# A change to a kernel

A Trainium2 kernel in Tile for eight cores. Each change is traced through the code before it is run; then its result is given, and at the end why.

## The inputs

From the reference program:

~~~python
kernel_name = 'mk_adaln_d1_jaxref_r8_bd6605'
~~~

The reference program's inputs, by name, type and shape, before any split over the cores:

~~~text
L0_attn_x: bfloat16 [1, 1024, 512]
L0_attn_in_proj_w: bfloat16 [18560, 512]
L0_attn_conv_w: bfloat16 [10240, 1, 4]
L0_attn_conv_b: bfloat16 [10240]
L0_attn_dt_bias: bfloat16 [128]
L0_attn_A_log: bfloat16 [128]
L0_attn_D: bfloat16 [128]
L0_attn_norm_w: bfloat16 [8192]
L0_attn_out_proj_w: bfloat16 [512, 8192]
L0_ffn_weight: bfloat16 [512, 512]
L0_ffn_bias: bfloat16 [512]
L0_c: bfloat16 [1, 512]
L0_wmod: bfloat16 [512, 3072]
~~~

## The kernel

This version passes the check below. Lines that stand in the diff are not repeated here, as marked.

~~~python
from concourse import mybir
import concourse.bass as bass
BF = mybir.dt.bfloat16
F32 = mybir.dt.float32
ALU = mybir.AluOpType
AF = mybir.ActivationFunctionType
S = 1024
HID = 512
NCH = 8
CL = 128
HPC = 16
GROUPS = [list(range(8))]
PE_CONV = (6, 7, 8, 9)
G0 = 5
PE_CONV1 = (7,)
def input_shard_spec():
    ax = ("core_a", "core_b", "hbm")
    return {
        "L0_attn_dt_bias": (ax,),
        "L0_attn_A_log": (ax,),
        "L0_attn_D": (ax,),
        "L0_attn_norm_w": (ax,),
# ... lines 23 to 43 stand in the diff
    x = ins["L0_attn_x"]
    w_in = ins["L0_attn_in_proj_w"]
    conv_w = ins["L0_attn_conv_w"]
# ... lines 47 to 53 stand in the diff
    with (
        tc.sbuf_pool(name="const", bufs=1) as cp,
        tc.sbuf_pool(name="work", bufs=2) as wp,
        tc.psum_pool(name="ps", bufs=2) as pp,
    ):
        def after(inst, first):
            tc.add_manual_dep(inst.ins, first.ins.name, mybir.DependencyInfo(mybir.DependencyClass.Sync, mybir.DependencyReason.DATA), reason="load behind the gather")
        xo = cp.tile([128, HID], BF, name="xo")
        SY.dma_start(out=xo[:], in_=x[0, bass.ds(pid * 128, 128), :])
        cT = cp.tile([128, 4], BF, name="cT")
        A.dma_start(out=cT[:], in_=ins["L0_c"].rearrange("o (k p) -> p (o k)", p=128))
        wm = cp.tile([128, 4, 384], BF, name="wm")
        A.dma_start(out=wm[:], in_=wmod.rearrange("(k p) c -> p k c", p=128))
        wraw = cp.tile([128, 18, HID], BF, name="wraw")
        wdt = cp.tile([16, HID], BF, name="wdt")
        SY.dma_start(out=wraw[:, 0, :], in_=w_in[bass.ds(pid * 128 + 16384, 128), :])
        SY.dma_start(out=wraw[:, 1, :], in_=w_in[bass.ds(pid * 128 + 17408, 128), :])
        SY.dma_start(out=wdt[:], in_=w_in[bass.ds(pid * 16 + 18432, 16), :])
        for i in range(2):
            SY.dma_start(out=wraw[:, 2 + 4 * i:6 + 4 * i, :], in_=w_in[bass.ds(pid * 1024 + (8192 + 512 * i), 512), :].rearrange("(t p) d -> p t d", p=128))
        ident = cp.tile([128, 128], BF, name="ident")
        P.memset(ident[:], 1.0)
        P.affine_select(out=ident[:], in_=ident[:], pattern=[[1, 128]], compare_op=ALU.is_equal, fill=0.0, base=0, channel_multiplier=-1)
        mhalf = cp.tile([128, 8], F32, name="mhalf")
        V.memset(mhalf[:], -0.5)
        epst = cp.tile([128, 1], F32, name="epst")
        V.memset(epst[:], 1e-5)
        ones = cp.tile([128, 128], BF, name="ones")
        V.memset(ones[:], 1.0)
        A.preload_act_table_set("natural_log_exp_and_others")
        cw = cp.tile([128, 10, 4], BF, name="cw")
        cb = cp.tile([128, 10], BF, name="cb")
        dtb = cp.tile([128, HPC], BF, name="dtb")
        alog = cp.tile([128, HPC], BF, name="alog")
        P.dma_start(out=cw[:, 0:1, :], in_=conv_w[bass.ds(pid * 128 + 8192, 128), :, :].rearrange("p a k -> p a k"))
        P.dma_start(out=cw[:, 1:2, :], in_=conv_w[bass.ds(pid * 128 + 9216, 128), :, :].rearrange("p a k -> p a k"))
        P.dma_start(out=cw[:, 2:10, :], in_=conv_w[bass.ds(pid * 1024, 1024), :, :].rearrange("(t p) a k -> p t (a k)", p=128))
        SY.dma_start(out=dtb[:], in_=ins["L0_attn_dt_bias"][:].unsqueeze(0).broadcast_to([128, HPC]))
        SY.dma_start(out=alog[:], in_=ins["L0_attn_A_log"][:].unsqueeze(0).broadcast_to([128, HPC]))
        tri = cp.tile([128, 128], BF, name="tri")
        P.memset(tri[:], 1.0)
        P.affine_select(out=tri[:], in_=tri[:], pattern=[[1, 128]], compare_op=ALU.is_ge, fill=0.0, base=0, channel_multiplier=-1)
        ut = cp.tile([128, 128], BF, name="ut")
        P.memset(ut[:], 1.0)
        P.affine_select(out=ut[:], in_=ut[:], pattern=[[-1, 128]], compare_op=ALU.is_gt, fill=0.0, base=0, channel_multiplier=1)
        halo = cp.tile([128, 10, 4], BF, name="halo")
        P.memset(halo[:], 0.0)
        wT = cp.tile([128, 4, 18, 128], BF, name="wT")
        hT = cp.tile([128, NCH, 4, CL], BF, name="hT")
        modv = cp.tile([128, 8, 3], F32, name="modv")
        mod = modv[:].rearrange("p r c -> p (r c)")
        evac = [0]
        def w_tile(t, tag="tp", dve=False):
            tp = pp.tile([128, 512], BF, name="tp", tag=tag)
            for k in range(4):
                T.transpose(tp[:, k * 128:(k + 1) * 128], wraw[:, t, k * 128:(k + 1) * 128], ident[:])
            evac[0] += 1
            if dve or evac[0] % 2:
# ... lines 112 to 118 stand in the diff
            V.bn_aggr(mv1[:], st1[:])
            ce = cp.tile([128, 4], F32, name="ce")
            A.activation(ce[:], cT[:], AF.Exp, scale=-1.0)
            lnv = cp.tile([128, 1], F32, name="lnv")
            A.activation(lnv[:], mv1[:, 1:2], AF.Ln, bias=epst[:])
            rs1 = cp.tile([128, 1], F32, name="rs1")
            A.activation(rs1[:], lnv[:], AF.Exp, scale=-0.5)
            csf = cp.tile([128, 4], F32, name="csf")
            V.tensor_scalar(ce[:], ce[:], 1.0, None, ALU.add)
            V.reciprocal(ce[:], ce[:])
            V.tensor_tensor(csf[:], cT[:], ce[:], ALU.mult)
            cs = cp.tile([128, 4, 2], BF, name="cs")
            V.tensor_copy(cs[:, :, 0], csf[:])
            V.tensor_tensor(cs[:, :, 1], csf[:], cs[:, :, 0], ALU.subtract)
            xn1 = cp.tile([128, HID], BF, name="xn1")
            V.tensor_scalar(xn1[:], xo[:], mv1[:, 0:1], rs1[:], ALU.subtract, ALU.mult)
            with tc.collective(replica_groups=GROUPS, shared_outs=[hT[:], modv[:]], sems=2) as cc:
                tp = pp.tile([128, 512], BF, name="tp", tag="tp")
                for k in range(4):
                    T.transpose(tp[:, k * 128:(k + 1) * 128], xn1[:, k * 128:(k + 1) * 128], ident[:])
                hs = cp.tile([128, 4, CL], BF, name="hs")
                hcopy = V.tensor_copy(hs[:].rearrange("p k t -> p (k t)"), tp[:])
                inc = cc.remote_dma_broadcast_einops(hT[:], hs[:], remote_sem=cc.sems[1], repeat="R p k t -> S p R k t")
                cc.wait_inc(cc.sems[1], inc, acquire=[hT[:]])
# ... lines 143 to 154 stand in the diff
            dd = cp.tile([128, 8], BF, name="dd")
            dv = ins["L0_attn_D"][:].rearrange("(t two) -> two t", two=2)
            for i in range(2):
                after(SY.dma_start(out=dd[i * 64:(i + 1) * 64, :], in_=dv[i:i + 1, :].broadcast_to([64, 8])), hcopy)
            woraw = cp.tile([128, 4, 1024], BF, name="woraw")
            after(SY.dma_start(out=woraw[:], in_=w_out.rearrange("(t p) i -> p t i", p=128)), hcopy)
            nw = cp.tile([128, 8], BF, name="nw")
            after(SY.dma_start(out=nw[:], in_=ins["L0_attn_norm_w"][:].rearrange("(t p) -> p t", p=128)), hcopy)
            for i in range(2):
                after(SY.dma_start(out=wraw[:, 10 + 4 * i:14 + 4 * i, :], in_=w_in[bass.ds(pid * 1024 + 512 * i, 512), :].rearrange("(t p) d -> p t d", p=128)), hcopy)
            wfraw = cp.tile([128, 4, HID], BF, name="wfraw")
            after(SY.dma_start(out=wfraw[:], in_=ins["L0_ffn_weight"].rearrange("(t p) i -> p t i", p=128)), hcopy)
            fbias = cp.tile([128, 4], BF, name="fbias")
            after(SY.dma_start(out=fbias[:], in_=ins["L0_ffn_bias"][:].rearrange("(t p) -> p t", p=128)), hcopy)
            xown = [cp.tile([16 * G0, HID], BF, name="xown0"), cp.tile([128 - 16 * G0, HID], BF, name="xown1")]
            for z in range(NCH):
                g_, zz = (0, z) if z < G0 else (1, z - G0)
                after(SY.dma_start(out=xown[g_][16 * zz:16 * zz + 16, :], in_=x[0, bass.ds(pid * 16 + 128 * z, 16), :]), hcopy)
            for t in range(2):
                w_tile(t)
            wdT = cp.tile([128, 4, 16], BF, name="wdT")
            tp = pp.tile([128, 512], BF, name="tp", tag="tp")
            for k in range(4):
                T.transpose(tp[:, k * 16:(k + 1) * 16], wdt[:, k * 128:(k + 1) * 128], ident[0:16, 0:16])
            V.tensor_copy(wdT[:].rearrange("p k c -> p (k c)"), tp[:, 0:64])
            eal = cp.tile([128, HPC], F32, name="eal")
            for t in range(2, 10):
                w_tile(t, ("dp", "tp")[t % 2])
                if t == 3:
                    A.activation(eal[:], alog[:], AF.Exp)
            V.tensor_scalar(mod[:, 4:8], mod[:, 4:8], 1.0, None, ALU.add)
            for k in range(4):
                V.tensor_scalar(hT[:, 0:4, k, :], hT[:, 0:4, k, :], mod[:, 4 + k:5 + k], mod[:, k:k + 1], ALU.mult, ALU.add)
            for k in range(4):
                if k < 2:
                    mod_done = V.tensor_scalar(hT[:, 4:8, k, :], hT[:, 4:8, k, :], mod[:, 4 + k:5 + k], mod[:, k:k + 1], ALU.mult, ALU.add)
                else:
                    A.activation(hT[:, 4:8, k, :], hT[:, 4:8, k, :], AF.Identity, scale=mod[:, 4 + k:5 + k], bias=mod[:, k:k + 1])
# ... lines 193 to 200 stand in the diff
            A.activation(za[:], zt[:], AF.Abs)
            A.activation(za[:], za[:], AF.Exp, scale=-1.0)
            A.activation(za[:], za[:], AF.Ln, bias=1.0)
            dt = cp.tile([128, NCH, HPC], F32, name="dt")
            V.scalar_tensor_tensor(dt[:], zt[:], 0.0, za[:], ALU.max, ALU.add)
# ... lines 206 to 234 stand in the diff
            if hf == 0:
                V.tensor_copy(halo[:, t, :], u[:, 512:516])
            return u
        def conv_dve(t, u):
            pr = wp.tile([128, 4, 512], BF, name="pr", bufs=1)
            for q in range(4):
# ... lines 241 to 247 stand in the diff
            for q in range(4):
                T.matmul(ps[:], lhsT=dgw[:, PE_CONV.index(t), q, :], rhs=u[:, 1 + q:513 + q], start=(q == 0), stop=(q == 3))
# ... lines 250 to 446 stand in the diff
                    for o in range(4):
                        T.transpose(tp[:, o * 128:(o + 1) * 128], wfraw[:, o, i * 128:(i + 1) * 128], ident[:])
                    A.copy(wfT[:, i, :], tp[:])
            def ffn_bias():
                sbs = cp.tile([128, 4, 2], BF, name="sbs")
                V.tensor_copy(sbs[:, :, 0], mod[:, 12:16])
                V.tensor_tensor(sbs[:, :, 1], mod[:, 12:16], sbs[:, :, 0], ALU.subtract)
# ... lines 454 to 461 stand in the diff
                V.tensor_tensor(gbb[:], gg[:, 1, :], fbias[:], ALU.mult)
                V.tensor_tensor(gbb[:], gbb[:], bsum[:], ALU.add)
# ... lines 464 to 505 stand in the diff
            def finish(i, z0, G, cc):
                M = 16 * G
                fo = (fin, fin1)[i]
                fp = pp.tile([M, 512], F32, name="fp", tag="yp")
                T.matmul(fp[:], lhsT=ones[:, 0:M], rhs=diagb[:].rearrange("p o c -> p (o c)"), start=True, stop=False)
                acc = pp.tile([M, 512], F32, name="acc", tag="ip")
                T.matmul(acc[:], lhsT=ident[0:M, 0:M], rhs=xown[i][:], start=True, stop=False)
                for zz in range(G):
                    T.matmul(acc[:], lhsT=sel[:, 80 - 16 * zz:80 - 16 * zz + M], rhs=recv[:, z0 + zz, :], start=False, stop=(zz == G - 1))
                st2 = wp.tile([M, 6], F32, name="st2")
                mv2 = wp.tile([M, 2], F32, name="mv2")
                V.bn_stats(st2[:], acc[:])
                V.bn_aggr(mv2[:], st2[:])
                lv2 = wp.tile([M, 1], F32, name="lv2")
                rs2 = wp.tile([M, 1], F32, name="rs2")
                A.activation(lv2[:], mv2[:, 1:2], AF.Ln, bias=epst[0:M, :])
                A.activation(rs2[:], lv2[:], AF.Exp, scale=-0.5)
                x2 = wp.tile([M, HID], F32, name="x2", tag=("x2", "pr")[i], bufs=1)
                xn2 = wp.tile([M, HID], BF, name="xn2", tag=("xn2", "u")[i], bufs=(1, 6)[i])
                V.tensor_scalar(xn2[:], acc[:], mv2[:, 0:1], rs2[:], ALU.subtract, ALU.mult)
                A.copy(x2[:], acc[:])
                h2 = wp.tile([128, 4, M], BF, name="h2", tag=("h2", "u")[i], bufs=(1, 6)[i])
                tp = pp.tile([128, 4, M], BF, name="tp", tag="tp")
                for k in range(4):
                    T.transpose(tp[:, k, :], xn2[:, k * 128:(k + 1) * 128], ident[0:M, 0:M])
                V.tensor_copy(h2[:], tp[:])
                for k in range(4):
                    T.matmul(fp[:], lhsT=h2[:, k, :], rhs=wfT[:, k, :], start=False, stop=(k == 3))
                res = wp.tile([M, HID], BF, name="res", tag=("res", "u")[i], bufs=(1, 6)[i])
                V.tensor_tensor(res[:], fp[:], x2[:], ALU.add)
                inc = cc.remote_dma_broadcast_einops(fo[:], res[:], remote_sem=cc.sems[2 * i + 1], repeat="R p f -> S p R f")
                cc.wait_inc(cc.sems[2 * i + 1], inc, acquire=[fo[:]])
                for zz in range(G):
                    q = (SY, A)[zz % 2] if i == 1 else SY
# ... lines 540 to 559 stand in the diff
~~~

## The check

Each version is built for the chip and then run in the instruction-level simulator with its race detector on. The run must end, and the outputs must be finite and agree with the reference within bounds. A version can fail by a data race, a semaphore race, a deadlock, NaN or inf, wrong values, a read of memory that it has not written, or a refusal by the build. The simulator fills memory that was never written with NaN and refuses most reads of bytes that still belong to an earlier tile. Tile gives a tile its slot at its first write; tiles of one tag take their slots in the order in which the code first writes them, while other ready work may be reordered; a deadlock over slots is found when the kernel is built.

## Change 1, to the kernel above

~~~diff
--- before.py
+++ after.py
@@ -23,21 +23,6 @@
         "L0_attn_out_proj_w": (None, ax),
         "L0_wmod": (None, ax),
     }
-class _Group:
-    def __init__(self, tc):
-        self.tc = tc
-        self.last = {}
-    def chain(self, key, inst):
-        self.mm(key, inst, True)
-    def mm(self, key, inst, first):
-        if first and key in self.last:
-            self.tc.add_manual_dep(
-                inst.ins,
-                self.last[key],
-                mybir.DependencyInfo(mybir.DependencyClass.NoSync, mybir.DependencyReason.SCHED_ONLY),
-                reason="psum group order",
-            )
-        self.last[key] = inst.ins.name
 def kernel(tc, ins, outs):
     nc = tc.nc
     out = outs[0]
@@ -47,7 +32,6 @@
     conv_b = ins["L0_attn_conv_b"]
     w_out = ins["L0_attn_out_proj_w"]
     wmod = ins["L0_wmod"]
-    grp = _Group(tc)
     V, A, P, T, SY = nc.vector, nc.scalar, nc.gpsimd, nc.tensor, nc.sync
     ACT_ENG, DVE_ENG = mybir.EngineType.Activation, mybir.EngineType.DVE
     pid = nc.partition_id()
@@ -112,7 +96,7 @@
                 V.tensor_copy(wT[:, :, t, :], tp[:].rearrange("p (k e) -> p k e", k=4))
             else:
                 A.copy(wT[:, :, t, :], tp[:].rearrange("p (k e) -> p k e", k=4))
-        with tc.manual_schedule(engines={ACT_ENG, DVE_ENG, mybir.EngineType.SP, mybir.EngineType.PE}):
+        with tc.manual_schedule(engines={ACT_ENG, DVE_ENG, mybir.EngineType.SP, mybir.EngineType.PE, mybir.EngineType.Pool}):
             st1 = cp.tile([128, 6], F32, name="st1")
             mv1 = cp.tile([128, 2], F32, name="mv1")
             V.bn_stats(st1[:], xo[:])
@@ -143,12 +127,17 @@
                 mps = pp.tile([128, 3, 2], F32, name="mps", tag="yp")
                 for v in range(3):
                     for k in range(4):
-                        m = T.matmul(mps[:, v, :], lhsT=wm[:, k, v * 128:(v + 1) * 128], rhs=cs[:, k, :], start=(k == 0), stop=(k == 3))
-                        grp.mm("mps", m, k == 0)
+                        T.matmul(mps[:, v, :], lhsT=wm[:, k, v * 128:(v + 1) * 128], rhs=cs[:, k, :], start=(k == 0), stop=(k == 3))
                 mown = cp.tile([128, 3], F32, name="mown")
                 V.tensor_reduce(mown[:], mps[:], axis=mybir.AxisListType.X, op=ALU.add)
                 inc = cc.remote_dma_broadcast_einops(modv[:], mown[:], remote_sem=cc.sems[0], repeat="R p v -> S p R v")
                 cc.wait_inc(cc.sems[0], inc, acquire=[modv[:]])
+            cwf = cp.tile([128, 10, 4], F32, name="cwf")
+            P.tensor_copy(cwf[:], cw[:])
+            dgw = cp.tile([128, len(PE_CONV), 4, 128], BF, name="dgw")
+            for n, t in enumerate(PE_CONV):
+                for q in range(4):
+                    P.tensor_scalar(dgw[:, n, q, :], ident[:], cwf[:, t, q:q + 1], None, ALU.mult)
             after(SY.dma_start(out=cb[:, 0:1], in_=conv_b[bass.ds(pid * 128 + 8192, 128)].rearrange("(p a) -> p a", a=1)), hcopy)
             SY.dma_start(out=cb[:, 1:2], in_=conv_b[bass.ds(pid * 128 + 9216, 128)].rearrange("(p a) -> p a", a=1))
             SY.dma_start(out=cb[:, 2:10], in_=conv_b[bass.ds(pid * 1024, 1024)].rearrange("(t p) -> p t", p=128))
@@ -193,8 +182,7 @@
             dps = pp.tile([128, NCH, HPC], F32, name="dps", tag="yp")
             for z in range(NCH):
                 for k in range(4):
-                    m = T.matmul(dps[:, z, :], lhsT=hT[:, z, k, :], rhs=wdT[:, k, :], start=(k == 0), stop=(k == 3))
-                    grp.mm("dps", m, k == 0)
+                    T.matmul(dps[:, z, :], lhsT=hT[:, z, k, :], rhs=wdT[:, k, :], start=(k == 0), stop=(k == 3))
             zt = cp.tile([128, NCH, HPC], F32, name="zt")
             V.tensor_tensor(zt[:], dps[:], dtb[:].unsqueeze(1).broadcast_to([128, NCH, HPC]), ALU.add)
             za = cp.tile([128, NCH, HPC], F32, name="za")
@@ -206,29 +194,18 @@
             V.tensor_scalar(dt[:], dt[:], 100.0, 0.0, ALU.min, ALU.max)
             av = cp.tile([128, NCH, HPC], BF, name="av")
             V.scalar_tensor_tensor(av[:], dt[:], -1.0, eal[:].unsqueeze(1).broadcast_to([128, NCH, HPC]), ALU.mult, ALU.mult)
-        sps = pp.tile([128, 3, 128], F32, name="sps", tag="yp")
-        for i, l in enumerate((ut, tri, ones)):
-            m = T.matmul(sps[:, i, :], lhsT=l[:], rhs=av[:].rearrange("p z h -> p (z h)"), start=True, stop=True)
-            grp.mm("sps", m, True)
         dec = cp.tile([128, 3, NCH, HPC], F32, name="dec")
-        cwf = cp.tile([128, 10, 4], F32, name="cwf")
-        dgw = cp.tile([128, len(PE_CONV), 4, 128], BF, name="dgw")
-        with tc.issue_after(mod_done.ins):
-            V.tensor_copy(cwf[:], cw[:])
         cbf = cp.tile([128, 10], F32, name="cbf")
         xs = cp.tile([128, 10, S], BF, name="xs")
         sg = cp.tile([128, 8, S], BF, name="sg")
-        last_mm = [None]
-        last_conv = [None]
         def in_proj_mm(t, hf):
             ps = pp.tile([128, 4, CL], F32, name="ips", tag="ip")
             for k in range(4):
-                last_mm[0] = T.matmul(ps[:], lhsT=wT[:, k, t, :], rhs=hT[:, 4 * hf:4 * hf + 4, k, :], start=(k == 0), stop=(k == 3))
+                T.matmul(ps[:], lhsT=wT[:, k, t, :], rhs=hT[:, 4 * hf:4 * hf + 4, k, :], start=(k == 0), stop=(k == 3))
             return ps[:].rearrange("p a b -> p (a b)")
-        def gate(j, hf):
-            A.activation(sg[:, j, hf * 512:(hf + 1) * 512], in_proj_mm(10 + j, hf), AF.Silu)
-        def conv_u(t, hf):
-            ps = in_proj_mm(t, hf)
+        def gate(j, hf, ps):
+            A.activation(sg[:, j, hf * 512:(hf + 1) * 512], ps, AF.Silu)
+        def conv_u(t, hf, ps):
             u = wp.tile([128, 516], BF, name="u", bufs=6)
             V.tensor_copy(u[:, 0:4], halo[:, t, :])
             A.copy(u[:, 4:516], ps)
@@ -241,7 +218,7 @@
                 V.tensor_scalar(pr[:, q, :], u[:, 1 + q:513 + q], cwf[:, t, q:q + 1], None, ALU.mult)
             V.tensor_tensor(pr[:, 0:2, :], pr[:, 0:2, :], pr[:, 2:4, :], ALU.add)
             co = wp.tile([128, 512], BF, name="co", bufs=6)
-            last_conv[0] = V.tensor_tensor(co[:], pr[:, 0, :], pr[:, 1, :], ALU.add)
+            V.tensor_tensor(co[:], pr[:, 0, :], pr[:, 1, :], ALU.add)
             return co
         def conv_pe(t, u, tag):
             ps = pp.tile([128, 512], F32, name="cps", tag=tag)
@@ -250,197 +227,247 @@
             return ps
         def conv_silu(t, hf, co):
             A.activation(xs[:, t, hf * 512:(hf + 1) * 512], co[:], AF.Silu, bias=cbf[:, t:t + 1])
-        ems = {}
-        ras = {}
-        def ra_mul(z):
+        ems, ras, sv = {}, {}, {z: {} for z in range(NCH)}
+        def RA(z):
             ra = wp.tile([128, HPC, 128], BF, name="ra", bufs=3)
             P.tensor_tensor(ra[:], av[:, z, :].unsqueeze(2).broadcast_to([128, HPC, 128]), tri[:].unsqueeze(1).broadcast_to([128, HPC, 128]), ALU.mult)
             ras[z] = ra
-        def decay_matrix(z):
+        def DF(z):
             em = wp.tile([128, HPC, 128], BF, name="em", bufs=4)
             for q in range(4):
                 dp = pp.tile([128, 512], F32, name="dp", tag="dp")
                 T.matmul(dp[:], lhsT=ut[:], rhs=ras[z][:, q * 4:(q + 1) * 4, :].rearrange("p h l -> p (h l)"), start=True, stop=True)
                 A.activation(em[:, q * 4:(q + 1) * 4, :].rearrange("p h l -> p (h l)"), dp[:], AF.Exp)
             ems[z] = em
-        woT = cp.tile([128, 8, HID], BF, name="woT")
-        sv = {}
-        def stage_a(z):
-            cs_ = slice(z * 128, (z + 1) * 128)
+        def tok(z):
+            return slice(z * 128, (z + 1) * 128)
+        def TR(z):
             xdt = wp.tile([128, HPC, 64], BF, name="xdt")
             for q in range(2):
                 tp = pp.tile([128, 512], BF, name="tp", tag="tp")
                 for i in range(4):
-                    T.transpose(tp[:, i * 128:(i + 1) * 128], xs[:, 2 + 4 * q + i, cs_], ident[:])
+                    T.transpose(tp[:, i * 128:(i + 1) * 128], xs[:, 2 + 4 * q + i, tok(z)], ident[:])
                 V.tensor_tensor(xdt[:, 8 * q:8 * q + 8, :], tp[:].rearrange("p (h c) -> p h c", h=8), dt[:, z, 8 * q:8 * q + 8].unsqueeze(2).broadcast_to([128, 8, 64]), ALU.mult)
-            sv[z] = {"xdt": xdt}
+            sv[z]["xdt"] = xdt
             if z < NCH - 1:
                 tp = pp.tile([128, 512], BF, name="tp", tag="tp")
-                T.transpose(tp[:, 0:128], xs[:, 0, cs_], ident[:])
+                T.transpose(tp[:, 0:128], xs[:, 0, tok(z)], ident[:])
                 btok = wp.tile([128, 128], BF, name="btok")
-                A.copy(btok[:], tp[:, 0:128])
+                V.tensor_copy(btok[:], tp[:, 0:128])
                 xdec = wp.tile([128, HPC, 64], BF, name="xdec")
                 P.tensor_tensor(xdec[:], xdt[:], dec[:, 0, z, :].unsqueeze(2).broadcast_to([128, HPC, 64]), ALU.mult)
                 sv[z].update(btok=btok, xdec=xdec)
-        def stage_m(z):
-            cs_ = slice(z * 128, (z + 1) * 128)
+        def CBM(z):
             em = ems[z]
             cbp = pp.tile([128, 128], F32, name="cbp", tag="tp")
-            T.matmul(cbp[:], lhsT=xs[:, 0, cs_], rhs=xs[:, 1, cs_], start=True, stop=True)
+            T.matmul(cbp[:], lhsT=xs[:, 0, tok(z)], rhs=xs[:, 1, tok(z)], start=True, stop=True)
             cbm = wp.tile([128, 128], BF, name="cbm")
             V.tensor_tensor(cbm[:], cbp[:], tri[:], ALU.mult)
             V.tensor_tensor(em[:], em[:], cbm[:].unsqueeze(1).broadcast_to([128, HPC, 128]), ALU.mult)
-        def stage_b(z):
-            cs_ = slice(z * 128, (z + 1) * 128)
-            st_prev = sv[z - 1]["st"] if z else None
-            if z > 0:
-                tl = wp.tile([128, HPC, 64], BF, name="tl")
-                for q in range(2):
-                    yo = pp.tile([128, 512], F32, name="dp", tag="dp")
-                    T.matmul(yo[:], lhsT=xs[:, 1, cs_], rhs=st_prev[:, q * 512:(q + 1) * 512], start=True, stop=True)
-                    V.tensor_tensor(tl[:, 8 * q:8 * q + 8, :], yo[:].rearrange("p (h c) -> p h c", h=8), dec[:, 1, z, 8 * q:8 * q + 8].unsqueeze(2).broadcast_to([128, 8, 64]), ALU.mult)
-                sv[z]["tl"] = tl
-            if z < NCH - 1:
-                st = wp.tile([128, 1024], BF, name="st")
+        def YO(z):
+            st_prev = sv[z - 1]["st"]
+            tl = wp.tile([128, HPC, 64], BF, name="tl")
+            for q in range(2):
+                yo = pp.tile([128, 512], F32, name="dp", tag="dp")
+                T.matmul(yo[:], lhsT=xs[:, 1, tok(z)], rhs=st_prev[:, q * 512:(q + 1) * 512], start=True, stop=True)
+                V.tensor_tensor(tl[:, 8 * q:8 * q + 8, :], yo[:].rearrange("p (h c) -> p h c", h=8), dec[:, 1, z, 8 * q:8 * q + 8].unsqueeze(2).broadcast_to([128, 8, 64]), ALU.mult)
+            sv[z]["tl"] = tl
+        def STD(z):
+            if 0 < z < NCH - 1:
+                std = wp.tile([128, HPC, 64], F32, name="std", bufs=1)
+                P.tensor_tensor(std[:], sv[z - 1]["st"][:].rearrange("p (h c) -> p h c", h=HPC), dec[:, 2, z, :].unsqueeze(2).broadcast_to([128, HPC, 64]), ALU.mult)
+                sv[z]["std"] = std
+        def SP(z):
+            if z == NCH - 1:
+                return
+            st = wp.tile([128, 1024], BF, name="st")
+            for q in range(2):
+                sp = pp.tile([128, 512], F32, name="dp", tag="dp")
+                T.matmul(sp[:], lhsT=sv[z]["btok"][:], rhs=sv[z]["xdec"][:, 8 * q:8 * q + 8, :].rearrange("p h c -> p (h c)"), start=True, stop=True)
                 if z > 0:
-                    std = wp.tile([128, HPC, 64], F32, name="std", bufs=1)
-                    P.tensor_tensor(std[:], st_prev[:].rearrange("p (h c) -> p h c", h=HPC), dec[:, 2, z, :].unsqueeze(2).broadcast_to([128, HPC, 64]), ALU.mult)
-                for q in range(2):
-                    sp = pp.tile([128, 512], F32, name="dp", tag="dp")
-                    T.matmul(sp[:], lhsT=sv[z]["btok"][:], rhs=sv[z]["xdec"][:, 8 * q:8 * q + 8, :].rearrange("p h c -> p (h c)"), start=True, stop=True)
-                    if z > 0:
-                        V.tensor_tensor(st[:, q * 512:(q + 1) * 512], std[:, 8 * q:8 * q + 8, :].rearrange("p h c -> p (h c)"), sp[:], ALU.add)
-                    else:
-                        V.tensor_copy(st[:, q * 512:(q + 1) * 512], sp[:])
-                sv[z]["st"] = st
-        def stage_c(z):
-            cs_ = slice(z * 128, (z + 1) * 128)
+                    V.tensor_tensor(st[:, q * 512:(q + 1) * 512], sv[z]["std"][:, 8 * q:8 * q + 8, :].rearrange("p h c -> p (h c)"), sp[:], ALU.add)
+                else:
+                    V.tensor_copy(st[:, q * 512:(q + 1) * 512], sp[:])
+            sv[z]["st"] = st
+        def C(z):
             em, xdt, tl = ems[z], sv[z]["xdt"], sv[z].get("tl")
             g = wp.tile([128, 8, 128], BF, name="g")
+            yps = [pp.tile([128, 4, 128], F32, name="yp", tag="yp") for q in range(2)]
             for q in range(2):
-                yp = pp.tile([128, 4, 128], F32, name="yp", tag="yp")
-                key = ("yp", z, q)
                 for i in range(4):
-                    grp.chain(key, T.matmul(yp[:, i, :], lhsT=diagD[:, 4 * q + i, :], rhs=xs[:, 2 + 4 * q + i, cs_], start=(i == 0), stop=False))
-                if tl is not None:
-                    for i in range(4):
-                        j = 4 * q + i
-                        grp.chain(key, T.matmul(yp[:, i, :], lhsT=tl[:, 2 * j:2 * j + 2, :].rearrange("p h c -> p (h c)"), rhs=ident[:], start=False, stop=False))
+                    T.matmul(yps[q][:, i, :], lhsT=diagD[:, 4 * q + i, :], rhs=xs[:, 2 + 4 * q + i, tok(z)], start=(i == 0), stop=False)
+            if tl is not None:
+                for j in range(8):
+                    T.matmul(yps[j // 4][:, j % 4, :], lhsT=tl[:, 2 * j:2 * j + 2, :].rearrange("p h c -> p (h c)"), rhs=ident[:], start=False, stop=False)
+            for q in range(2):
                 for h in range(8):
                     i, e = h // 2, h % 2
-                    grp.chain(key, T.matmul(yp[64 * e:64 * e + 64, i, :], lhsT=xdt[:, 8 * q + h, :], rhs=em[:, 8 * q + h, :], start=False, stop=(h >= 6)))
-                gi = V.tensor_tensor(g[:, 4 * q:4 * q + 4, :], yp[:], sg[:, 4 * q:4 * q + 4, cs_], ALU.mult)
-            sv[z].update(g=g, gi=gi)
-        def square(z):
+                    T.matmul(yps[q][64 * e:64 * e + 64, i, :], lhsT=xdt[:, 8 * q + h, :], rhs=em[:, 8 * q + h, :], start=False, stop=(h >= 6))
+                V.tensor_tensor(g[:, 4 * q:4 * q + 4, :], yps[q][:], sg[:, 4 * q:4 * q + 4, tok(z)], ALU.mult)
+            sv[z]["g"] = g
+        def SQ(z):
             g2 = wp.tile([128, 8, 128], BF, name="g2", bufs=1)
-            for q in range(2 if z == NCH - 1 else 1):
-                sl = slice(4 * q, 4 * q + 4) if z == NCH - 1 else slice(0, 8)
+            n = 2 if z == NCH - 1 else 1
+            for q in range(n):
+                sl = slice(8 // n * q, 8 // n * (q + 1))
                 A.activation(g2[:, sl, :], sv[z]["g"][:, sl, :], AF.Square)
             sv[z]["g2"] = g2
-        def stage_d(z):
-            g, g2 = sv[z]["g"], sv[z]["g2"]
+        def OP(z):
             op = pp.tile([128, 512], F32, name="op", tag="ip")
             for j in range(8):
-                T.matmul(op[:], lhsT=g[:, j, :], rhs=woT[:, j, :], start=(j == 0), stop=(j == 7))
+                T.matmul(op[:], lhsT=sv[z]["g"][:, j, :], rhs=woT[:, j, :], start=(j == 0), stop=(j == 7))
+            sv[z]["op"] = op
+        def SS(z):
             ssq = pp.tile([128, 1], F32, name="ssq", tag="tp")
             for j in range(8):
-                mm = T.matmul(ssq[:], lhsT=g2[:, j, :], rhs=ones[:, 0:1], start=(j == 0), stop=(j == 7))
+                T.matmul(ssq[:], lhsT=sv[z]["g2"][:, j, :], rhs=ones[:, 0:1], start=(j == 0), stop=(j == 7))
             vs = wp.tile([128, 1], F32, name="vs")
             rs = wp.tile([128, 1], F32, name="rs")
-            if z < 4:
+            if z < 3:
                 V.tensor_scalar(vs[:], ssq[:], 1.0 / 1024, 1e-5, ALU.mult, ALU.add)
                 P.tensor_tensor(rs[:], vs[:], mhalf[:, 0:1], ALU.pow)
             else:
                 A.activation(vs[:], ssq[:], AF.Ln, scale=1.0 / 1024, bias=epst[:])
                 A.activation(rs[:], vs[:], AF.Exp, scale=-0.5)
-            A.activation(send[:, z, :], op[:], AF.Copy, scale=rs[:])
-            return mm
-        with tc.manual_schedule(engines={ACT_ENG, mybir.EngineType.Pool}):
+            A.activation(send[:, z, :], sv[z]["op"][:], AF.Copy, scale=rs[:])
+        woT = cp.tile([128, 8, HID], BF, name="woT")
+        nwf = cp.tile([128, 8], F32, name="nwf")
+        ddf = cp.tile([128, 8], F32, name="ddf")
+        diagD = cp.tile([128, 8, 128], BF, name="diagD")
+        gg = cp.tile([128, 2, 4], F32, name="gg")
+        gsg = cp.tile([128, 4], F32, name="gsg")
+        with tc.manual_schedule(engines={ACT_ENG, DVE_ENG, mybir.EngineType.PE, mybir.EngineType.Pool}):
             us, cos = {}, {}
+            sps = pp.tile([128, 3, 128], F32, name="sps", tag="yp")
             for t in range(10):
-                us[t] = conv_u(t, 0)
+                us[t] = conv_u(t, 0, in_proj_mm(t, 0))
                 if t == 1:
+                    for i, l in enumerate((ut, tri, ones)):
+                        T.matmul(sps[:, i, :], lhsT=l[:], rhs=av[:].rearrange("p z h -> p (z h)"), start=True, stop=True)
                     A.activation(dec[:].rearrange("p a z h -> p a (z h)"), sps[:], AF.Exp)
-                    ra_mul(0)
-                    ra_mul(1)
-                    ra_mul(2)
+                    RA(0)
+                    RA(1)
+                    RA(2)
                 if t not in PE_CONV:
                     cos[t] = conv_dve(t, us[t])
-                if t == 2:
-                    with tc.issue_after(last_conv[0].ins):
-                        V.tensor_copy(cbf[:], cb[:])
-                        for n, c in enumerate(PE_CONV):
-                            for q in range(4):
-                                V.tensor_scalar(dgw[:, n, q, :], ident[:], cwf[:, c, q:q + 1], None, ALU.mult)
                 if t == 7:
-                    decay_matrix(0)
-                    ra_mul(3)
-            nwf = cp.tile([128, 8], F32, name="nwf")
-            ddf = cp.tile([128, 8], F32, name="ddf")
-            diagD = cp.tile([128, 8, 128], BF, name="diagD")
-            gg = cp.tile([128, 2, 4], F32, name="gg")
-            gsg = cp.tile([128, 4], F32, name="gsg")
-            behind = last_mm[0].ins
+                    DF(0)
+            V.tensor_copy(cbf[:], cb[:])
+            P.tensor_copy(ddf[:], dd[:])
+            for j in range(8):
+                P.tensor_scalar(diagD[:, j, :], ident[:], ddf[:, j:j + 1], None, ALU.mult)
+            P.tensor_copy(nwf[:], nw[:])
+            P.tensor_scalar(mod[:, 16:20], mod[:, 16:20], 1.0, None, ALU.add)
+            for i, v in enumerate((2, 5)):
+                mv = mod[:, 4 * v:4 * v + 4]
+                V.tensor_scalar(gg[:, i, :], mv, -1.0, None, ALU.mult)
+                V.tensor_tensor(gg[:, i, :], gg[:, i, :], mv, ALU.max)
+                V.tensor_scalar(gg[:, i, :], gg[:, i, :], 0.25, None, ALU.max)
+                V.tensor_scalar(gsg[:], mv, 0.0, 2.0, ALU.is_ge, ALU.mult)
+                V.tensor_scalar(gsg[:], gsg[:], -1.0, None, ALU.add)
+                V.tensor_tensor(gg[:, i, :], gg[:, i, :], gsg[:], ALU.mult)
+            DF(1)
+            w = 10
             for t in (0, 1, 6, 2, 7, 3, 8, 4, 9, 5):
                 if t in PE_CONV:
                     cos[t] = conv_pe(t, us[t], "yp")
+                    for i in range(2):
+                        w_tile(w, dve=True)
+                        w += 1
                 conv_silu(t, 0, cos[t])
             pend = []
             def flush(n):
                 while len(pend) > n:
                     conv_silu(*pend.pop(0))
-            def do(kind, t):
+            def ev(kind, t, ps):
                 if kind == "x":
-                    u1 = conv_u(t, 1)
+                    u1 = conv_u(t, 1, ps)
                     pend.append((t, 1, conv_pe(t, u1, "ip") if t in PE_CONV1 else conv_dve(t, u1)))
-                elif kind == "h":
-                    gate(t, 0)
                 else:
-                    gate(t, 1)
-            conv_end = last_conv[0].ins
-            stage_a(0)
-            stage_m(0)
+                    gate(t, 0 if kind == "h" else 1, ps)
+            def mm(kind, t):
+                return in_proj_mm(t if kind == "x" else 10 + t, 0 if kind == "h" else 1)
+            def do(*items):
+                for kind, t in items:
+                    ev(kind, t, mm(kind, t))
+                    flush(2)
+            do(("h", 0), ("h", 1))
+            TR(0)
+            CBM(0)
+            do(("h", 2), ("h", 3))
             for o in range(4):
                 A.activation(wfraw[:, o, :], wfraw[:, o, :], AF.Sign)
-            with tc.issue_after(conv_end):
-                V.tensor_copy(ddf[:], dd[:])
-                for j in range(8):
-                    V.tensor_scalar(diagD[:, j, :], ident[:], ddf[:, j:j + 1], None, ALU.mult)
-            with tc.issue_after(behind):
-                for t in range(10, 18):
-                    w_tile(t, dve=True)
-            for kind, t in [("h", 0), ("h", 1), ("h", 2), ("x", 0), ("h", 3), ("h", 4), ("x", 1), ("h", 5), ("h", 6), ("h", 7)]:
-                do(kind, t)
-                if t == 2:
-                    stage_b(0)
-            with tc.issue_after(conv_end):
-                V.tensor_copy(nwf[:], nw[:])
-                V.tensor_scalar(mod[:, 16:20], mod[:, 16:20], 1.0, None, ALU.add)
-                for i, v in enumerate((2, 5)):
-                    mv = mod[:, 4 * v:4 * v + 4]
-                    V.tensor_scalar(gg[:, i, :], mv, -1.0, None, ALU.mult)
-                    V.tensor_tensor(gg[:, i, :], gg[:, i, :], mv, ALU.max)
-                    V.tensor_scalar(gg[:, i, :], gg[:, i, :], 0.25, None, ALU.max)
-                    V.tensor_scalar(gsg[:], mv, 0.0, 2.0, ALU.is_ge, ALU.mult)
-                    V.tensor_scalar(gsg[:], gsg[:], -1.0, None, ALU.add)
-                    V.tensor_tensor(gg[:, i, :], gg[:, i, :], gsg[:], ALU.mult)
-                for o in range(4):
-                    V.tensor_scalar(woraw[:, o, :], woraw[:, o, :], gg[:, 0, o:o + 1], None, ALU.mult)
+            for o in range(4):
+                V.tensor_scalar(woraw[:, o, :], woraw[:, o, :], gg[:, 0, o:o + 1], None, ALU.mult)
+            do(("x", 0), ("h", 4))
+            SP(0)
+            do(("h", 5))
             for j in range(8):
                 tp = pp.tile([128, 512], BF, name="tp", tag="tp")
                 for o in range(4):
                     T.transpose(tp[:, o * 128:(o + 1) * 128], woraw[:, o, j * 128:(j + 1) * 128], ident[:])
                 V.tensor_scalar(woT[:, j, :], tp[:], nwf[:, j:j + 1], None, ALU.mult)
+                if j == 3:
+                    do(("h", 6))
+            do(("x", 1), ("h", 7))
+            RA(3)
+            RA(4)
             send = cp.tile([128, NCH, HID], BF, name="send", tag="wraw")
-            work = [
-                [("x", 2), ("g", 0), ("x", 3), ("g", 1), ("x", 4), ("g", 2)],
-                [("x", 5), ("g", 3), ("x", 6), ("g", 4), ("x", 7), ("g", 5)],
-                [("x", 8), ("g", 6), ("x", 9), ("g", 7)],
-                [],
-            ]
             wfT = cp.tile([128, 4, HID], BF, name="wfT")
             diagb = cp.tile([128, 4, 128], BF, name="diagb")
             sel = cp.tile([128, 176], BF, name="sel")
+            for z in range(4):
+                C(z)
+                STD(z + 1)
+                TR(z + 1)
+                YO(z + 1)
+                SQ(z)
+                if z == 0:
+                    do(("x", 2), ("g", 0))
+                    CBM(1)
+                    do(("g", 1))
+                    OP(0)
+                    SS(0)
+                    do(("x", 3), ("g", 2))
+                    SP(1)
+                    do(("x", 4))
+                elif z == 1:
+                    flush(0)
+                    DF(2)
+                    OP(1)
+                    DF(3)
+                    CBM(2)
+                    p0 = mm("x", 5)
+                    DF(4)
+                    RA(5)
+                    SS(1)
+                    ev("x", 5, p0)
+                    SP(2)
+                    do(("x", 6), ("g", 3), ("g", 4))
+                elif z == 2:
+                    do(("x", 7), ("g", 5))
+                    CBM(3)
+                    OP(2)
+                    do(("x", 8))
+                    SS(2)
+                    do(("g", 6), ("x", 9))
+                    SP(3)
+                    do(("g", 7))
+                    flush(0)
+                    RA(6)
+                else:
+                    CBM(4)
+                    A.preload_act_table_set("natural_log_exp_and_others")
+                    DF(5)
+                    OP(3)
+                    RA(7)
+                    for o in range(4):
+                        V.tensor_scalar(wfraw[:, o, :], wfraw[:, o, :], gg[:, 1, o:o + 1], None, ALU.mult)
+                    SS(3)
+                    SP(4)
+            recv = cp.tile([128, NCH, HID], BF, name="recv", tag="woraw")
+            fin = cp.tile([16 * G0, NCH, HID], BF, name="fin", tag="wT")
+            fin1 = cp.tile([128 - 16 * G0, NCH, HID], BF, name="fin1", tag="hT")
             def ffn_weights():
                 for i in range(4):
                     tp = pp.tile([128, 512], BF, name="tp", tag="tp")
@@ -454,8 +481,7 @@
                 bps = pp.tile([128, 4, 2], F32, name="bps", tag="tp")
                 for o in range(4):
                     for i in range(4):
-                        m = T.matmul(bps[:, o, :], lhsT=wfT[:, i, o * 128:(o + 1) * 128], rhs=sbs[:, i, :], start=(i == 0), stop=(i == 3))
-                        grp.mm("bps", m, i == 0)
+                        T.matmul(bps[:, o, :], lhsT=wfT[:, i, o * 128:(o + 1) * 128], rhs=sbs[:, i, :], start=(i == 0), stop=(i == 3))
                 gbb = cp.tile([128, 4], F32, name="gbb")
                 bsum = cp.tile([128, 4], F32, name="bsum")
                 V.tensor_reduce(bsum[:], bps[:], axis=mybir.AxisListType.X, op=ALU.add)
@@ -464,42 +490,10 @@
                 for o in range(4):
                     V.tensor_scalar(diagb[:, o, :], ident[:], gbb[:, o:o + 1], None, ALU.mult)
                 for i in range(4):
-                    P.tensor_scalar(wfT[:, i, :], wfT[:, i, :], mod[:, 16 + i:17 + i], None, ALU.mult)
+                    V.tensor_scalar(wfT[:, i, :], wfT[:, i, :], mod[:, 16 + i:17 + i], None, ALU.mult)
                 V.memset(sel[:], 0.0)
                 with nc.allow_low_precision("one-hot"):
                     V.tensor_reduce(sel[:, 80:96], ident[:].rearrange("p (r t) -> p t r", t=16), axis=mybir.AxisListType.X, op=ALU.add)
-            for o in range(4):
-                P.tensor_scalar(wfraw[:, o, :], wfraw[:, o, :], gg[:, 1, o:o + 1], None, ALU.mult)
-            for z in range(4):
-                stage_c(z)
-                stage_a(z + 1)
-                if z == 0:
-                    decay_matrix(1)
-                    decay_matrix(2)
-                    decay_matrix(3)
-                if z == 3:
-                    A.preload_act_table_set("natural_log_exp_and_others")
-                    decay_matrix(4)
-                    ra_mul(7)
-                    decay_matrix(5)
-                square(z)
-                stage_m(z + 1)
-                for kind, t in work[z]:
-                    do(kind, t)
-                    flush(2)
-                if z == 1:
-                    ffn_weights()
-                if z == 2:
-                    flush(0)
-                stage_b(z + 1)
-                stage_d(z)
-                if z < 3:
-                    ra_mul(4 + z)
-            with tc.issue_after(sv[3]["gi"].ins):
-                ffn_bias()
-            recv = cp.tile([128, NCH, HID], BF, name="recv", tag="woraw")
-            fin = cp.tile([16 * G0, NCH, HID], BF, name="fin", tag="wT")
-            fin1 = cp.tile([128 - 16 * G0, NCH, HID], BF, name="fin1", tag="hT")
             def exchange(i, z0, G, cc):
                 inc = cc.remote_dma_broadcast_einops(recv[:, z0:z0 + G, :], send[:, z0:z0 + G, :], remote_sem=cc.sems[2 * i], rearrange="R (S t) z F -> S (R t) z F", sizes={"t": 16})
                 cc.wait_inc(cc.sems[2 * i], inc, acquire=[recv[:, z0:z0 + G, :]])
@@ -540,20 +534,28 @@
                     q.dma_start(out=out[0, (z0 + zz) * 128:(z0 + zz + 1) * 128, :].rearrange("(r t) f -> t r f", t=16), in_=fo[16 * zz:16 * zz + 16, :, :])
             with tc.collective(replica_groups=GROUPS, shared_outs=[recv[:], fin[:], fin1[:]], sems=4) as cc:
                 for z in range(4, 8):
-                    stage_c(z)
+                    C(z)
                     if z < 7:
-                        stage_a(z + 1)
-                    if z < 6:
-                        decay_matrix(z + 2)
-                    square(z)
-                    if z < 7:
-                        stage_m(z + 1)
-                        stage_b(z + 1)
-                    mm = stage_d(z)
+                        STD(z + 1)
+                        TR(z + 1)
+                        YO(z + 1)
+                        SQ(z)
+                        CBM(z + 1)
+                        OP(z)
+                        if z < 6:
+                            DF(z + 2)
+                        SS(z)
+                        SP(z + 1)
+                    else:
+                        SQ(z)
+                        OP(z)
+                        SS(z)
                     if z == 4:
                         exchange(0, 0, G0, cc)
+                        ffn_weights()
+                    if z == 5:
+                        ffn_bias()
                     if z == 6:
-                        with tc.issue_after(mm.ins):
-                            finish(0, 0, G0, cc)
+                        finish(0, 0, G0, cc)
                 exchange(1, G0, NCH - G0, cc)
                 finish(1, G0, NCH - G0, cc)
~~~

### Trace

1. The diff, hunk by hunk.
   - `_Group` and every `grp` call go. These were NoSync order edges between PSUM groups.
   - The first `tc.manual_schedule` gains Pool.
   - `cwf` and `dgw` move to GpSimd inside that block.
   - `sps`, `last_mm`, `last_conv` and the `issue_after` blocks go. `gate` and `conv_u` now take `ps`.
   - `conv_dve` drops a handle.
   - The stages are split into `RA`, `DF`, `TR`, `CBM`, `YO`, `STD`, `SP`, `C`, `SQ`, `OP`, `SS`. PSUM tags used: tp, dp, yp, ip.
   - The second manual block now fixes the order on ACT, DVE, PE and Pool, where it had fixed only ACT and Pool. `ddf` and `diagD` move to GpSimd, and the items are reordered by hand.
   - `ffn_bias` scales `wfT` on DVE instead of GpSimd.
   - The last collective calls the split stages, and `finish(0)` loses its `issue_after`.

2. `class _Group` gone: can PSUM groups in one bank interleave? In `mps` each (v, k) group runs to `stop` before the next begins, and PE is in the manual list. `dps` is in the same block. The Trainium skill's PSUM page says a second `first_mm` in a bank clears the first group's bits, so order matters here. It also says PSUM writes land in issue order. `bps` and `sps` are also inside a block that lists PE. In `C`, `start=(i == 0)` comes once per `yps[q]`, and the two tiles are two banks. Columns whose bits were cleared are overwritten by their `diagD` matmul, and later matmuls add. Closed.

3. New GpSimd operands: `cwf`, `cw`, `dgw`, `ident`, `ddf`, `dd`, `diagD`, `nwf`, `nw`, `mod[:, 16:20]`. All are `cp` tiles, so SBUF, and none is PSUM. `cw` is filled by three DMAs before `P.tensor_copy(cwf[:], cw[:])`; `dd` and `nw` are loaded before the second block. `cbf` is written by `V.tensor_copy(cbf[:], cb[:])` ahead of the first `conv_silu`. Every byte has a writer.

4. SBUF rings during the first ten convolutions. `u` has `bufs=6`: t = 0..5 are each consumed by `conv_dve` in the same trip, and us[6..9] wait for `conv_pe`, so four stay live. `co` has `bufs=6`: six tiles (t = 0..5) are live and the six slots hold them. `ra` has `bufs=3`: RA(0..2) fill it, DF(0) and DF(1) free two, then RA(3) and RA(4) follow. `em` has `bufs=4`: DF(0), DF(1), later DF(2), DF(3), then DF(4) after C(0) has read em 0. All fit.

5. Now the PSUM rings under a fixed order. `pp` has `bufs=2`, and tags tp, dp, yp, ip take 8 banks, which is all of PSUM. Tag "ip" serves `ips`, `cps` when called with `"ip"`, `op` and `acc`. Could three ip tiles be live at once? Three things stretch a lifetime. One is `OP(z)`, whose tile is read only by the last line of `SS(z)`. Another is `p0 = mm("x", 5)`, read at `ev`. The third is `conv_pe(t, u1, "ip") if t in PE_CONV1`, with `PE_CONV1 = (7,)`, whose tile sits in `pend` until `conv_silu`.

6. First trip, z = 0: `OP(0)` and `SS(0)` are adjacent, so `op` is read before the next `mm`. Fine. Trip z = 1: `OP(1)` takes one slot and `p0` the other. Between them and `SS(1)` come only DF, CBM and RA, on tags dp and tp. `SS(1)` frees `op` and `ev("x", 5, p0)` frees `p0`. Two live, two slots.

7. `pend` through z = 1: `flush(0)` empties it. `ev("x", 5, p0)` makes it [5]. `do(("x", 6), ("g", 3), ("g", 4))` makes it [5, 6], and `flush(2)` pops nothing.

8. Trip z = 2, `do(("x", 7), ("g", 5))`: `mm` writes `ips` 7 in slot a. `conv_u` reads it on ACT. `conv_pe` writes `cps` 7 in slot b. `pend` = [5, 6, 7], and `flush(2)` pops 5 only. For ("g", 5), `ips` takes slot a after the ACT copy, and `gate` reads it. `pend` = [6, 7], so `cps` 7 still holds slot b.

9. Next, `CBM(3)` uses tp. `OP(2)` takes slot a once `gate` 5 has read it. Its only reader is `A.activation(send[:, z, :], sv[z]["op"][:], AF.Copy, scale=rs[:])` in `SS(2)`.

10. Then `do(("x", 8))`, whose first act is `mm("x", 8)`: a new ip tile. Slot a holds `op` 2 and slot b holds `cps` 7. Is either reader earlier on ACT? `SS(2)` stands on the line after this `do`. The `flush(2)` after `ev` sees [6, 7, 8] and pops 6, so `conv_silu` of 7 comes later still, when ("x", 9) is flushed. ACT order is therefore `A.copy(u[:, 4:516], ps)` for x 8, `conv_silu` 6, `SS(2)`'s copy, `conv_silu` 7.

11. Could ACT run `SS(2)` ahead of that copy? The block lists `ACT_ENG`, so ACT keeps the written order. The copy waits for the x 8 matmul, the matmul waits for an ip slot, and both slots wait for ACT instructions behind the copy. PE is listed as well, so `SS(2)`'s `ssq` matmuls also stand behind x 8. No branch or timing enters; the loop is closed on every schedule.

12. Remaining places. `std` has `bufs=1`, and std of z+1 is written after `SP(z)` has read std of z, so it passes. In the last trips `OP(z)` is followed by DF on dp and then `SS(z)`, so ip has room. `ffn_weights` moves after `exchange(0, ...)`, with `wfraw` scaled at z = 3 first. Nothing here precedes step 10.

13. The forecast: three live tiles of tag "ip" (`cps` 7, `op` 2, `ips` x 8) against two slots, with ACT and PE held to the written order. The wait cycle over slots is certain and should be found when the kernel is scheduled, before any value is computed. No earlier refusal was found in the printed lines.

Verdict before the run: it deadlocks (chance of passing: 4 in 100).

### Result

The version deadlocked.

~~~text
concourse.bass_interp.DeadlockException: Deadlock detected!
Tile ips_1288 (needed by I-1289, InstMatmult from kernel.py::204) is waiting for a slot of tag 'ip' of pool 'ps' (bufs=2); all of that tag's slots are held by cps_1262, op_1279.
If the tiles on a line above must be live at the same time, raise bufs= for their tag or give some of them another tag.
Core 0, ins I-1290, InstMatmult from kernel.py::204 deadlocked waiting for instruction I-1289, InstMatmult from kernel.py::204 to start in instruction I-1290
Core 0, ins I-1291, InstMatmult from kernel.py::204 deadlocked waiting for instruction I-1290, InstMatmult from kernel.py::204 to start in instruction I-1291
Core 0, ins I-1295, InstTensorCopy from kernel.py::211 deadlocked waiting for instruction I-1292, InstMatmult from kernel.py::204 to complete in instruction I-1295
Core 0, ins I-1297, InstTensorScalarPtr from kernel.py::218 deadlocked waiting for instruction I-1295, InstTensorCopy from kernel.py::211 to complete in instruction I-1297
Core 0, ins I-1298, InstTensorScalarPtr from kernel.py::218 deadlocked waiting for instruction I-1295, InstTensorCopy from kernel.py::211 to complete in instruction I-1298
Core 0, ins I-1298, InstTensorScalarPtr from kernel.py::218 deadlocked waiting for instruction I-1297, InstTensorScalarPtr from kernel.py::218 to start in instruction I-1298
Core 0, ins I-1299, InstTensorScalarPtr from kernel.py::218 deadlocked waiting for instruction I-1298, InstTensorScalarPtr from kernel.py::218 to start in instruction I-1299
Core 0, ins I-1300, InstTensorScalarPtr from kernels/tile_own_f0588bbb6
~~~

## Trying a fix

Step 10 of the trace found this fault. In the message ips_1288, needed by I-1289, is the tile of `mm("x", 8)`; cps_1262 is `conv_pe` of 7 and op_1279 is `OP(2)`. They hold both slots of tag 'ip' in pool 'ps' (bufs=2).

~~~diff
--- before.py
+++ after.py
@@ -449,6 +449,6 @@
                     CBM(3)
                     OP(2)
+                    SS(2)
                     do(("x", 8))
-                    SS(2)
                     do(("g", 6), ("x", 9))
                     SP(3)
~~~

`SS(2)` now reads `op` 2 before `mm("x", 8)`, so at most `cps` 7 and one other ip tile are live. x 8, g 6 and x 9 then use that other slot in turn, and `flush(2)` after x 9 frees `cps` 7. `SS(2)` needs only `g2`, `g` and a tp slot, all ready earlier. A race or a later fault that the deadlock hid is the remaining risk; the recounted rings of dp, yp, em, ra and `st` show none. Chance of passing: 85 in 100.

The patched version passed the check.

The run confirms the forecast: with `SS(2)` ahead of `do(("x", 8))` the check passes, though the patched version was not run on a chip. The patch cures the fault. It gives up the placing of x 8's matmuls between `OP(2)` and `SS(2)`. "`SS(2)` needs only `g2`, `g` and a tp slot" is false: it reads `op` and not `g`, and for z < 3 it also waits for `P.tensor_tensor(rs[:], ...)`.

## Why change 1 failed

A tile keeps its slot until its last reader has run, and a manual block keeps each listed engine in written order. The first rule shows in the message; the second comes from `tc.manual_schedule`. ACT was listed before the change too, and its order alone closes the loop, because the readers of `op` 2 and `cps` 7 stand on ACT behind the copy of x 8. What is new is that `("x", 8)` stands between `OP(2)` and `SS(2)` while `cps` 7 waits in `pend`; the new listing of PE is not needed for the fault. Before the change, `stage_d` wrote `op` and its reader with no other ip tile between. In trip z = 2, `flush(0)` stood ahead of `stage_d`, so no `cps` tile was still waiting in `pend`. In trip z = 1, `cps` 7 did wait across `stage_d`, but it and `op` filled only the two slots, and `op` was read before the next ip tile.

On a chip. The build stops while the instructions are being ordered, so no program exists and nothing reaches a chip.

The trace in hindsight. The forecast was right, by the true cause. Steps 8 to 11 decided it: they named `cps` 7, `op` 2 and the x 8 tile, the same three as the message.

Step 4's count of `ra` stands, and the ip counts of steps 6 to 9 also recount correctly. Four details are wrong, and none bears on the verdict. Step 1 says that `sps` goes, but it moves into the second block. Step 1 also calls all the `grp` edges edges between PSUM groups, but `chain` tied each matmul on one `yp` tile to the one before it. Step 2 speaks of a (v, k) group in `mps`, where there is one group for each v, summed over k. Step 12 puts DF between `OP(z)` and `SS(z)` in the last trips, which holds only for z = 4 and 5; for z = 6 and 7 the two are adjacent.

Step 12 passes `std`, the last trips and `ffn_weights` briefly. The deadlock alone does not test them, but the patched version passed the check with those lines unchanged.

To carry over. When a change reorders work in a block that fixes the order of an engine, list at every allocation the tiles of that tag whose last reader is still to come, including readers delayed in a queue such as `pend`, and compare with `bufs`. Where the slots are all held, the order deadlocks if every reader that could free one stands behind an instruction that waits for the new tile.
